# A change to a kernel

A Trainium2 kernel in Tile. Each change is traced through the code before it is run; then its result is given, and at the end why.

## The inputs

From the reference program:

~~~python
kernel_name = 'mk_seq_preln_d1_jaxref_r4_7d0c1f'
~~~

The reference program's inputs, by name, type and shape:

~~~text
L0_attn_dense: float32 [4, 1024, 256]
L0_attn_adj_rows: int32 [32768]
L0_attn_adj_cols: int32 [32768]
L0_attn_adj_vals: float32 [32768]
L0_attn_wq: float32 [256, 64]
L0_attn_wk: float32 [256, 64]
L0_attn_wv_w: float32 [256, 256]
L0_attn_wv_b: float32 [256]
L0_attn_qkv_w: float32 [256, 1536]
L0_attn_out_w: float32 [512, 256]
L0_attn_out_b: float32 [256]
L0_attn_conv_w: float32 [8, 1, 33, 1]
L0_ffn_Wr: float32 [8, 256]
L0_ffn_W1: float32 [8, 1024, 256]
L0_ffn_W2: float32 [8, 256, 1024]
L0_ffn_W3: float32 [8, 1024, 256]
~~~

## The kernel

This version passes the check below. Parts that the changes do not touch are left out, as marked.

~~~python
from contextlib import ExitStack
import concourse.bass as bass
import concourse.tile as tile
from concourse import bass_isa, mybir
from concourse.masks import make_identity
from concourse._compat import with_exitstack
F32 = mybir.dt.float32
BF16 = mybir.dt.bfloat16
I32 = mybir.dt.int32
AF = mybir.ActivationFunctionType
ALU = mybir.AluOpType
AX = mybir.AxisListType
PSUM = bass.MemoryType.PSUM
DRAM = bass.MemoryType.DRAM
P = 128
B, N, D = 4, 1024, 256
NT = N // P
KD = D // P
H, DH, M = 8, 64, 64
NP = H // 2
GL = P // (N // M)
CK = 33
CW = P + CK - 1
E = 32768
EC = E // P
CC = 88
EG = 8
DQ = 64
PL = 2
REST = 4
KB = 22
NX, FF = 8, 1024
NF = FF // P
NR = NX - 1
REG = B * N
NS = B * N // P + NR
SP = 64
ROWS = NR * REG + 8 * P
PINV = 6
EPS = 1e-5
@with_exitstack
def tile_kernel(
    ctx: ExitStack,
    tc: tile.TileContext,
    dense: bass.AP,
    adj_rows: bass.AP,
    adj_cols: bass.AP,
    adj_vals: bass.AP,
    wq: bass.AP,
    wk: bass.AP,
    wv_w: bass.AP,
    wv_b: bass.AP,
    qkv_w: bass.AP,
    out_w: bass.AP,
    out_b: bass.AP,
    conv_rev: bass.AP,
    wr_t: bass.AP,
    w1_t: bass.AP,
    w2_t: bass.AP,
    w3_t: bass.AP,
    out: bass.AP,
):
    nc = tc.nc
    mm = nc.tensor.matmul
    def pool(name, bufs=1, **kw):
        return tc.tile_pool(name=name, bufs=bufs, **kw)
    const = ctx.enter_context(pool("const"))
    main = ctx.enter_context(pool("main", 8))
    dram = ctx.enter_context(pool("dram", space=DRAM))
    dense_v = dense.rearrange("b (t p) d -> p t b d", p=P)
    out_v = out.rearrange("b (t p) d -> p t b d", p=P)
    x = []
    for t in range(NT):
        xt = main.tile([P, B, D], F32, tag="x", name=f"x{t}")
        nc.sync.dma_start(out=xt, in_=dense_v[:, t])
        x.append(xt)
    ident = const.tile([P, P], F32, name="ident")
    make_identity(nc, ident)
    eps = const.tile([P, 1], F32, name="eps")
    nc.gpsimd.memset(eps, EPS)
    ones = const.tile([P, P], F32, name="ones")
    nc.gpsimd.memset(ones, 1.0)
    iota_i = const.tile([P, P], I32, name="iota_i")
    nc.gpsimd.iota(iota_i, pattern=[[1, P]], base=0, channel_multiplier=0)
    iota = const.tile([P, P], F32, name="iota")
    nc.vector.tensor_copy(iota, iota_i)
    desc = const.tile([P, NX - 1], F32, name="desc")
    nc.vector.tensor_scalar(desc, iota[:, : NX - 1], -1.0, float(NX - 1), ALU.mult, ALU.add)
    identb = const.tile([P, P], BF16, name="identb")
    nc.vector.tensor_copy(identb, ident)
    def norm_stats(xt, t, what):
        mv = main.tile([P, B, 2], F32, tag="mv", name=f"mv{what}{t}", bufs=2)
        for b in range(B):
            st = main.tile([P, 6], F32, tag="st", name=f"st{what}{t}_{b}", bufs=4)
            nc.vector.bn_stats(st, xt[:, b, :])
            nc.vector.bn_aggr(mv[:, b, :], st)
        rstd = main.tile([P, B], F32, tag="rstd" + what, name=f"rstd{what}{t}")
        nmr = main.tile([P, B], F32, tag="nmr" + what, name=f"nmr{what}{t}")
        std = main.tile([P, B], F32, tag="std", name=f"std{what}{t}", bufs=2)
        nc.scalar.activation(std, mv[:, :, 1], AF.Sqrt, bias=eps)
        nc.vector.reciprocal(rstd, std)
        nc.vector.scalar_tensor_tensor(nmr, mv[:, :, 0], -1.0, rstd, ALU.mult, ALU.mult)
        return rstd, nmr
    def evac(i, dst, src, scale=None):
        if i % 2:
            if scale is None:
                nc.scalar.copy(dst, src)
            else:
                nc.scalar.activation(dst, src, AF.Copy, scale=scale)
        elif scale is None:
            nc.vector.tensor_copy(dst, src)
        else:
            nc.vector.tensor_scalar_mul(dst, src, scale)
    stats, scattered = [], []
    xg = const.tile([P, NT, D], F32, name="xg")
    a_d = [dram.tile([N * N, 1], F32, name=f"a_d{i}") for i in range(PL)]
    k_d = dram.tile([N, DQ], F32, name="k_d")
    conv_d = dram.tile([H, P * (CW + 1)], F32, name="conv_d")
    edges_end = ctx.enter_context(ExitStack())
    ed = edges_end.enter_context(pool("edges"))
    row_lo = ed.tile([P, EC], BF16, name="row_lo")
    row_hi = ed.tile([P, EC], BF16, name="row_hi")
    last3 = ed.tile([P, 3, EC], BF16, name="last3")
    lastv = ed.tile([P, NT], F32, name="lastv")
    good = ed.tile([P, NT], F32, name="good")
    qn = ed.tile([P, NT, DQ], F32, name="qn")
    kn = ed.tile([P, NT, DQ], F32, name="kn")
    keys = [ed.tile([P, EC], F32, name=f"key{i}") for i in range(3)]
    packed = [ed.tile([P, CC], F32, name=f"packed{i}") for i in range(3)]
    cell = ed.tile([P, CC], I32, name="cell")
    pval = ed.tile([P, CC], F32, name="pval")
    most = ed.tile([P, 1], F32, name="most")
    over = ed.tile([P, 1], I32, name="over")
    one_lo = ed.tile([P, CC // 4, 32, 4], BF16, name="one_lo")
    one_hi = ed.tile([P, 32, CC], BF16, name="one_hi")
    def split3(dst, src, tmp):
        for i in range(3):
            nc.vector.tensor_copy(dst(i), src)
            if i < 2:
                nc.vector.tensor_tensor(tmp, src, dst(i), ALU.subtract)
                src = tmp
    def edge_keys(et, rows_i, cols_i, vals):
        def wide(name, dt=F32):
            return et.tile([P, EC], dt, name=name, bufs=1)
        place, rf, rin = wide("place", I32), wide("rf"), wide("rin")
        nc.vector.tensor_scalar(place, rows_i, P - 1, None, ALU.bitwise_and)
        nc.vector.tensor_copy(row_lo, place)
# ... lines 148 to 160 left out
        n = et.tile([P, 1], F32, name="n")
# ... lines 162 to 166 left out
        nc.vector.tensor_scalar(mask, rin, -1.0, None, ALU.mult)
        what = rows_i
        nc.vector.scalar_tensor_tensor(what, cf, float(N), rf, ALU.mult, ALU.add)
        for i, key in enumerate(keys):
            if i:
                bits = vals.bitcast(I32)
                if i == 1:
                    nc.vector.tensor_scalar(
                        what, bits, 16, 0xFFFF, ALU.arith_shift_right, ALU.bitwise_and
                    )
                else:
                    nc.vector.tensor_scalar(what, bits, 0xFFFF, None, ALU.bitwise_and)
            nc.vector.tensor_tensor(what, what, place, ALU.bitwise_or)
            nc.vector.tensor_tensor(key.bitcast(I32), what, mask, ALU.bitwise_and)
        nc.vector.tensor_tensor(neg, neg, vals, ALU.mult)
        split3(lambda i: last3[:, i], neg, neg)
    def pick(keys, to):
        for key, s in zip(keys, to):
            nc.vector.max(s, key)
            nc.vector.match_replace(key, s, key, 0.0)
    def value(val, picked, b):
        _, b1, b2 = (s.bitcast(I32) for s in picked)
        nc.vector.tensor_scalar(b, b1, 0xFFFF, 16, ALU.bitwise_and, ALU.logical_shift_left)
        nc.vector.tensor_scalar(val.bitcast(I32), b2, 0xFFFF, None, ALU.bitwise_and)
        nc.vector.tensor_tensor(val.bitcast(I32), val.bitcast(I32), b, ALU.bitwise_or)
    def edge_pack(et, cs):
        w = cs.stop - cs.start
        b, none = et.tile([P, w], I32, name="pb"), et.tile([P, w], F32, name="none")
        first = packed[0][:, cs]
        nc.vector.tensor_scalar(none, first, 0.0, float(N * N), ALU.is_equal, ALU.mult)
        nc.vector.tensor_scalar(b, first.bitcast(I32), N * N - 1, None, ALU.bitwise_and)
        nc.vector.tensor_tensor(cell[:, cs], b, none, ALU.add)
        value(pval[:, cs], [s[:, cs] for s in packed], b)
        for i in range(cs.start, cs.stop):
# ... lines 201 to 206 left out
            if i and i % REST == 0:
                tc.add_manual_dep(
# ... lines 209 to 213 left out
    def edge_hots(et):
        lo, hi = et.tile([P, CC], BF16, name="lo5"), et.tile([P, CC], BF16, name="hi5")
        b = et.tile([P, CC], I32, name="hb")
        none = et.tile([P, CC], F32, name="hnone")
# ... lines 218 to 234 left out
    def edge_last(et, ps, gs):
        for g in gs:
            cs = slice(g * 16, g * 16 + 16)
            oh = et.tile([P, P, 16], BF16, tag="ohl", name=f"ohl{g}")
# ... lines 239 to 241 left out
            hi = et.tile([P, NT, 16], BF16, tag="hil", name=f"hil{g}")
# ... lines 243 to 246 left out
            rt = et.tile([P, 3, NT, 16], BF16, tag="rtl", name=f"rtl{g}")
# ... lines 248 to 252 left out
            pb = ps.tile([P, 512], F32, tag="ps", name=f"pl3_{g}")
# ... lines 254 to 257 left out
            if g:
                add = et.tile([P, NT], F32, tag="ladd", name=f"ladd{g}", bufs=2)
# ... lines 260 to 263 left out
    iota_x = ed.tile([P, P, 16], BF16, name="iota_x")
    nc.vector.tensor_copy(iota_x, iota.unsqueeze(2).to_broadcast([P, P, 16]))
    with ExitStack() as at:
# ... lines 267 to 273 left out
        rows_i = ap.tile([P, EC], I32, name="rows_i", bufs=1)
        cols_i = ap.tile([P, EC], I32, name="cols_i", bufs=1)
        vals = ap.tile([P, EC], F32, name="vals", bufs=1)
        for dst, src in ((rows_i, adj_rows), (cols_i, adj_cols), (vals, adj_vals)):
            nc.scalar.dma_start(out=dst, in_=src.rearrange("(p c) -> p c", c=EC))
        edge_keys(ap, rows_i, cols_i, vals)
        wqkv = hw.tile([P, KD, 3 * H * DH], F32, name="wqkv")
        nc.scalar.dma_start(out=wqkv, in_=qkv_w.rearrange("(k p) f -> p k f", p=P))
        wo = wp.tile([P, NP, D], F32, name="wo")
        nc.scalar.dma_start(out=wo, in_=out_w.rearrange("(c p) d -> p c d", p=P))
        wv_sb = const.tile([P, KD, D], F32, name="wv_sb")
        nc.scalar.dma_start(out=wv_sb, in_=wv_w.rearrange("(k p) d -> p k d", p=P))
        wvb = const.tile([P, D], F32, name="wvb")
        nc.scalar.dma_start(out=wvb, in_=wv_b.partition_broadcast(P))
        outb = const.tile([P, D], F32, name="outb")
        nc.scalar.dma_start(out=outb, in_=out_b.partition_broadcast(P))
        wr_sb = const.tile([P, KD, NX], F32, name="wr_sb")
        nc.scalar.dma_start(out=wr_sb, in_=wr_t.rearrange("(k p) e -> p k e", p=P))
        zero = ap.tile([P, N // 2], F32, name="zero", bufs=1)
# ... lines 293 to 308 left out
        band = wp.tile([P, H, CW], F32, name="band")
# ... lines 310 to 312 left out
        jbd = wp.tile([P, P], F32, name="jbd")
# ... lines 314 to 317 left out
        for c in (7, 15, 13):
            idc[c] = wp.tile([P, P], F32, name=f"id{c}")
            nc.gpsimd.tensor_scalar(idc[c], ident, float(c), None, ALU.mult)
        qbd = hw.tile([P, NP, B, P], F32, name="qbd")
        kbd = hw.tile([P, NP, P], F32, name="kbd")
        xbd = wp.tile([P, NP, P], F32, name="xbd")
        bbd = wp.tile([P, NP, P], F32, name="bbd")
        for z in (qbd, kbd, xbd, bbd):
            nc.gpsimd.memset(z, 0.0)
        d0T = hw.tile([P, KD, N], F32, name="d0T")
        klt = ap.tile([P, NP, B, M], F32, name="klt", bufs=1)
        pT = ap.tile([P, KD, B, M], F32, name="pT", bufs=1)
        rounds = [range(t * CC // 8 // NT, (t + 1) * CC // 8 // NT) for t in range(NT)]
        halves = {5: slice(0, 48), CC // 8 - 1: slice(48, CC)}
        for t in range(NT):
# ... lines 333 to 338 left out
            dt = ap.tile([P, B, D], F32, tag="dt", name=f"dt{t}")
# ... lines 340 to 344 left out
            tt = ap.tile([P, KD, B, P], F32, tag="tt", name=f"dT{t}")
            for k in range(KD):
                pt = ps.tile([P, B, P], F32, tag="ps", name=f"ptr{t}_{k}")
# ... lines 348 to 356 left out
        L = N // M
        for c in range(NP):
            pl = ps.tile([P, 2, B * M], F32, tag="ps", name=f"pl{c}")
# ... lines 360 to 371 left out
        a2 = ap.tile([P, B * NP, M], F32, name="a2", bufs=1)
        rsum = wp.tile([P, B * NP], F32, name="rsum")
        for h2 in range(2):
            pa2 = ps.tile([P, 8, M], F32, tag="ps", name=f"pa2_{h2}")
# ... lines 376 to 378 left out
            mx = ap.tile([P, 8], F32, tag="mx", name=f"mx2_{h2}")
# ... lines 380 to 383 left out
            sm = ap.tile([P, 8], F32, tag="sm", name=f"sm2_{h2}")
# ... lines 385 to 388 left out
        pcs = psw.tile([P, 2, 512], F32, tag="wide", name="pcs")
# ... lines 390 to 393 left out
        rc = wp.tile([P, 2], F32, name="rc")
        nc.vector.tensor_reduce(rc[:, 0:1], rsum, AX.X, ALU.max)
        nc.vector.tensor_reduce(rc[:, 1:2], pcs, AX.XY, ALU.max)
        rcm = wp.tile([P, 2], F32, name="rcm")
        nc.gpsimd.partition_all_reduce(rcm, rc, P, bass_isa.ReduceOp.max)
        isc = wp.tile([P, 1], F32, name="isc")
# ... lines 400 to 407 left out
        def zt(tag, name):
            return (ap if tag == "zT" else hp).tile([P, NP, P], F32, tag=tag, name=name)
        xT = wp.tile([P, NP, P], F32, name="xT")
        pxt = psz.tile([P, NP, P], F32, tag="pz", name="pxt")
# ... lines 412 to 417 left out
        def prod(name, lhsT, rhs):
            pz = psz.tile([P, NP, P], F32, tag="pz", name=name)
            for c in range(NP):
                mm(pz[:, c, :], lhsT=lhsT[:, c, :], rhs=rhs[:, c, :], start=True, stop=True)
            return pz
        def less(dst, c, pz):
            nc.vector.scalar_tensor_tensor(
                dst, pz, -1.0, idc[c].unsqueeze(1).to_broadcast([P, NP, P]), ALU.mult, ALU.add
            )
# ... lines 427 to 441 left out
        v = wp.tile([P, NT, H * DH], F32, name="v")
        for s in range(NT):
            pv = ps.tile([P, 512], F32, tag="ps", name=f"pv{s}")
# ... lines 445 to 450 left out
        for c in range(NP):
            qT = hp.tile([P, N], F32, tag="qT", name=f"qT{c}")
            kT = hp.tile([P, N], F32, tag="kT", name=f"kT{c}", bufs=1)
            for i, dst in ((0, qT), (1, kT)):
                f0 = i * H * DH + c * P
                for n2 in range(2):
                    pq = ps.tile([P, 512], F32, tag="ps", name=f"pq{c}_{i}_{n2}")
# ... lines 458 to 462 left out
            p3 = psw.tile([P, N], F32, tag="wide", name=f"p3_{c}")
# ... lines 464 to 466 left out
            mx3 = hp.tile([P, 1], F32, tag="mx3", name=f"mx3_{c}")
            nc.vector.tensor_reduce(mx3, p3, AX.X, ALU.max, negate=True)
            e3 = hp.tile([P, N], F32, tag="e3", name=f"e3_{c}", bufs=1)
            s3 = hp.tile([P, 1], F32, tag="s3", name=f"s3_{c}")
            nc.scalar.activation(e3, p3, AF.Exp, bias=mx3, accum_out=s3)
            nc.vector.reciprocal(s3, s3)
            e3T = hp.tile([P, NT, P], F32, tag="e3T", name=f"e3T{c}", bufs=1)
            for n2 in range(2):
                pt = ps.tile([P, 4, P], F32, tag="ps", name=f"pt3_{c}_{n2}")
# ... lines 476 to 479 left out
            pb = ps.tile([P, P], F32, tag="ps", name=f"pb{c}")
# ... lines 481 to 486 left out
            at1 = ap.tile([P, N], F32, tag="a1T", name=f"a1T{c}", bufs=NP)
            a1T.append(at1)
            for n2 in range(2):
                p1 = ps.tile([P, 8, M], F32, tag="ps", name=f"p1_{c}_{n2}")
# ... lines 491 to 494 left out
                mx = hp.tile([P, 8], F32, tag="mx", name=f"mx1_{c}_{n2}")
                nc.vector.tensor_reduce(mx, p1, AX.X, ALU.max)
                a1 = hp.tile([P, 8, M], F32, tag="a1", name=f"a1_{c}_{n2}")
                nc.vector.tensor_tensor(a1, p1, mx.unsqueeze(2).to_broadcast([P, 8, M]), ALU.subtract)
                nc.scalar.activation(a1, a1, AF.Exp)
                sm = hp.tile([P, 8], F32, tag="sm", name=f"sm1_{c}_{n2}")
# ... lines 501 to 503 left out
                pt = ps.tile([P, 4, P], F32, tag="ps", name=f"pt1_{c}_{n2}")
# ... lines 505 to 517 left out
        for c in range(NP):
            ot = a1T[c]
            oT.append(ot)
            for n2 in range(2):
                lo, hi = n2 * 512, n2 * 512 + 512
                po = ps.tile([P, 512], F32, tag="ps", name=f"po{c}_{n2}")
                mm(po, lhsT=zb[:, c, :], rhs=a1T[c][:, lo:hi], start=True, stop=False)
                for j in range(2):
                    h = 2 * c + j
                    reach = []
                    for s in range(NT):
                        o0 = s * P - CK // 2
                        a, b = max(o0, lo), min(o0 + CW, hi)
                        if a < b:
                            reach.append((s, a, b, a - o0))
                    for n, (s, a, b, j0) in enumerate(reach):
                        mm(po[64 * j : 64 * j + 64, a - lo : b - lo],
                           lhsT=v[:, s, h * DH : (h + 1) * DH], rhs=band[:, h, j0 : j0 + b - a],
                           start=False, stop=(n == len(reach) - 1))
                evac(n2, ot[:, lo:hi], po)
        for t in range(NT):
            px = ps.tile([P, D], F32, tag="ps", name=f"px{t}")
# ... lines 540 to 543 left out
        wqk = ep.tile([P, KD, P], F32, name="wqk", bufs=1)
        nc.sync.dma_start(out=wqk[:, :, 0:64], in_=wq.rearrange("(k p) d -> p k d", p=P))
        nc.sync.dma_start(out=wqk[:, :, 64:128], in_=wk.rearrange("(k p) d -> p k d", p=P))
        e0T = ep.tile([P, KD, N], F32, name="e0T", bufs=1)
        for t in range(NT):
            rstd, nmr = stats[t]
            e0 = ep.tile([P, D], F32, tag="e0", name=f"e0_{t}", bufs=3)
            nc.vector.tensor_scalar(e0, x[t][:, 0, :], rstd[:, 0:1], nmr[:, 0:1], ALU.mult, ALU.add)
            nc.vector.tensor_tensor(e0, e0, xg[:, t, :], ALU.add)
            pt = ps.tile([P, 512], F32, tag="ps", name=f"pte{t}")[:, 0 : KD * P].rearrange(
# ... lines 554 to 558 left out
        for n2 in range(2):
            ts = slice(n2 * 4, n2 * 4 + 4)
            pq = ps.tile([P, 4, 2 * DQ], F32, tag="ps", name=f"pqk{n2}")
            for i in range(4):
# ... lines 563 to 566 left out
            nc.vector.tensor_scalar_mul(qn[:, ts], pq[:, :, 0:DQ], 0.125)
        nc.sync.dma_start(out=k_d.rearrange("(t p) d -> p t d", p=P), in_=kn)
        pce = ps.tile([P, 512], F32, tag="ps", name="pce")
        for i in range(CC):
            mm(pce[0:32, 0:32], lhsT=one_lo[:, i // 4, :, i % 4], rhs=one_hi[:, :, i],
               start=(i == 0), stop=(i == CC - 1))
        spread = ep.tile([32, 4, P], F32, name="spread", bufs=1)
# ... lines 574 to 578 left out
        edges = wp.tile([32, NT, 4], F32, name="edges")
        nc.vector.tensor_copy(edges.rearrange("p t h -> p (t h)"), pce[0:32, 0:32])
        pn = ps.tile([P, 512], F32, tag="ps", name="pn")
        for h in range(4):
            mm(pn[:, 0:NT], lhsT=spread[:, h, :], rhs=edges[:, :, h], start=(h == 0), stop=False)
        onesb = wp.tile([P, 1], BF16, name="onesb")
        nc.vector.memset(onesb, 1.0)
        av = []
        for c in range(NT):
            av.append(late.tile([P, N], F32, tag="T", name=f"av{c}"))
            for i in range(PL):
                ac = ep.tile([P, N], F32, tag="ac", name=f"ac{c}_{i}") if i else av[c]
                nc.sync.dma_start(out=ac, in_=a_v[i][:, c])
                nz = ep.tile([P, NT, P], BF16, tag="nz", name=f"nz{c}_{i}")
                nc.vector.tensor_scalar(
# ... lines 594 to 600 left out
            for t in range(NT):
                mm(pn[:, t : t + 1], lhsT=nz[:, t, :], rhs=onesb,
                   start=False, stop=(c == NT - 1 and t == NT - 1))
        nc.vector.tensor_scalar(good, pn[:, 0:NT], -0.5, None, ALU.is_gt)
        bad = wp.tile([P, NT], BF16, name="bad")
        nc.vector.tensor_scalar(bad, pn[:, 0:NT], -0.5, None, ALU.is_lt)
        fan = ep.tile([P, 4, 32, 4], BF16, name="fan", bufs=1)
# ... lines 608 to 610 left out
        ptab = ps.tile([P, 512], F32, tag="ps", name="ptab")[:, 0:32].rearrange(
# ... lines 612 to 616 left out
        lane_i = wp.tile([P, 1], I32, name="lane_i")
        nc.gpsimd.iota(lane_i, pattern=[[1, 1]], base=0, channel_multiplier=1)
        nc.vector.tensor_scalar(lane_i, lane_i, 3, None, ALU.bitwise_and)
        lane = wp.tile([P, 1], F32, name="lane")
        nc.vector.tensor_copy(lane, lane_i)
        col4 = wp.tile([P, 4], F32, name="col4")
        nc.vector.tensor_scalar(col4, iota[:, 0:4], lane, None, ALU.is_equal)
        table = ep.tile([P, 4, 32], BF16, name="table", bufs=1)
# ... lines 625 to 628 left out
        lo_t = ep.tile([P, CC // 4, P], BF16, name="lo_t", bufs=1)
        for g in range(0, CC // 4, 8):
            n = min(8, CC // 4 - g)
            pt = ps.tile([P, 8, P], BF16, tag="ps", name=f"plo{g}")
# ... lines 633 to 637 left out
        hit = ep.tile([P, CC], F32, name="hit", bufs=1)
        for g in range(0, CC, 16):
            n = min(16, CC - g)
            pk = ps.tile([P, 16, 32], F32, tag="ps", name=f"pk{g}")
# ... lines 642 to 645 left out
            hx = ep.tile([P, 16, 32], F32, tag="hx", name=f"hx{g}")
# ... lines 647 to 651 left out
        nbad = wp.tile([P, 1], F32, name="nbad")
        nc.vector.tensor_reduce(nbad, hit, AX.X, ALU.add)
        worst = wp.tile([P, 1], F32, name="worst")
# ... lines 655 to 657 left out
        taken = ep.tile([P, CC], I32, name="taken", bufs=1)
        nc.vector.tensor_scalar(taken, hit, -1.0, None, ALU.mult)
        for s3 in packed:
            b = s3.bitcast(I32)
            nc.vector.tensor_tensor(b, b, taken, ALU.bitwise_and)
    rc_ = ctx.enter_context(pool("r", side="right"))
    wpool = ctx.enter_context(pool("w", 2, side="right"))
    ph = ctx.enter_context(pool("ph", 4, space=PSUM))
    po_ = ctx.enter_context(pool("po", 2, space=PSUM))
    pm = ctx.enter_context(pool("pm", 2, space=PSUM))
    latest = [None]
    def load_expert(e, name):
        return load_up(e, name) + (load_down(e, name),)
    def load_up(e, name):
        w1 = wpool.tile([P, KD, FF], F32, tag="w1", name=f"w1_{name}")
        w3 = wpool.tile([P, KD, FF], F32, tag="w3", name=f"w3_{name}")
        for dst, src in ((w1, w1_t), (w3, w3_t)):
            latest[0] = nc.sync.dma_start(
                out=dst, in_=src[e, :, :].rearrange("o (k p) f -> p (o k) f", p=P)
            ).ins
        return w1, w3
    def load_down(e, name):
        w2 = wpool.tile([P, NF, D], F32, tag="w2", name=f"w2_{name}")
        latest[0] = nc.sync.dma_start(
            out=w2, in_=w2_t[e, :, :].rearrange("o (f p) d -> p (o f) d", p=P)
        ).ins
        return w2
    meta_d = dram.tile([ROWS, 4], F32, name="meta_d")
    y_d = dram.tile([B * N, D], F32, name="y_d")
    r_d = dram.tile([B * N, D], F32, name="r_d")
    low = rc_.tile([P, P], F32, name="low")
# ... lines 689 to 693 left out
    tok = rc_.tile([P, NT * B], F32, name="tok")
    own = rc_.tile([P, 1], F32, name="own")
    start = rc_.tile([P, NR], F32, name="start")
    nc.vector.tensor_scalar(start, iota[:, 0:NR], float(REG), None, ALU.mult)
    alpha = const.tile([P, NT], F32, name="alpha")
    nalpha = const.tile([P, NT], F32, name="nalpha")
    val = [None] * NT
    def turned(pl, xt, name):
        tt = pl.tile([P, KD, B, P], F32, tag="tt", name=f"tv{name}", bufs=1)
        for k in range(KD):
            pt = pm.tile([P, B, P], F32, tag="pm", name=f"ptv{name}_{k}")
            for b in range(B):
                nc.tensor.transpose(pt[:, b, :], xt[:, b, k * P : (k + 1) * P], ident)
            evac(k, tt[:, k], pt)
        return tt
    def values(t, tt, ps, tag):
        vt = late.tile([P, B, D], F32, tag="T", name=f"val{t}")
        val[t] = vt
        for b2 in range(2):
            bs = slice(2 * b2, 2 * b2 + 2)
            pv = ps.tile([P, 2, D], F32, tag=tag, name=f"pval{t}_{b2}")
            for i in range(2):
# ... lines 716 to 721 left out
    with ExitStack() as tl:
        sp = tl.enter_context(pool("s", 2))
        tok_i = sp.tile([P, NT * B], I32, name="tok_i", bufs=1)
        nc.gpsimd.iota(tok_i, pattern=[[P, NT], [N, B]], base=0, channel_multiplier=1)
        nc.vector.tensor_copy(tok, tok_i)
        own_i = sp.tile([P, 1], I32, name="own_i", bufs=1)
        nc.gpsimd.iota(own_i, pattern=[[1, 1]], base=0, channel_multiplier=1)
        nc.vector.tensor_copy(own, own_i)
        free = sp.tile([P, ROWS // P // 8, 4], F32, name="free", bufs=1)
        nc.gpsimd.memset(free, 0.0)
        nc.gpsimd.memset(free[:, :, 1:2], float(1 << 20))
        for rows in meta_d.rearrange("(q p c) w -> q p c w", q=8, p=P):
            nc.gpsimd.dma_start(out=rows, in_=free)
        w_all = load_expert(slice(0, 1), "a")
        def dot(dst, g):
            m = sp.tile([P, NT, DQ], F32, tag="m", name="m")
            nc.vector.tensor_tensor(m, g, qn, ALU.mult)
            nc.vector.tensor_reduce(dst, m, AX.X, ALU.add)
        def direct(keys, name, acc, first, last):
            def some(what, dt=F32):
                return sp.tile([P, EG], dt, tag="d" + what, name=f"d{what}{name}")
            picked = [some(f"p{i}") for i in range(3)]
            pick(keys, picked)
            b0 = picked[0].bitcast(I32)
            b, col, dv, lo, hi = some("b", I32), some("c", I32), some("v"), some("l"), some("h")
            nc.vector.tensor_scalar(col, b0, 10, N - 1, ALU.logical_shift_right, ALU.bitwise_and)
            kg = sp.tile([P, EG, DQ], F32, tag="kg", name=f"kg{name}")
            for i in range(EG):
                nc.gpsimd.indirect_dma_start(
                    out=kg[:, i, :], out_offset=None, in_=k_d,
                    in_offset=bass.IndirectOffsetOnAxis(ap=col[:, i : i + 1], axis=0),
                )
            value(dv, picked, b)
            nc.vector.tensor_scalar(b, b0, P - 1, None, ALU.bitwise_and)
            nc.vector.tensor_copy(lo, b)
            nc.vector.tensor_scalar(b, b0, 7, NT - 1, ALU.logical_shift_right, ALU.bitwise_and)
            nc.vector.tensor_copy(hi, b)
            oh = sp.tile([P, EG, P], F32, tag="oh", name=f"oh{name}")
            shape = [P, EG, P]
            nc.vector.tensor_tensor(
                oh, lo.unsqueeze(2).to_broadcast(shape), iota.unsqueeze(1).to_broadcast(shape),
                ALU.is_equal,
            )
            hv = sp.tile([P, EG, NT], F32, tag="hv", name=f"hv{name}")
            shape = [P, EG, NT]
            nc.vector.tensor_tensor(
                hv, hi.unsqueeze(2).to_broadcast(shape),
                iota[:, 0:NT].unsqueeze(1).to_broadcast(shape), ALU.is_equal,
            )
            nc.vector.tensor_tensor(hv, hv, dv.unsqueeze(2).to_broadcast(shape), ALU.mult)
            for i in range(EG):
                kv = sp.tile([P, NT, DQ], F32, tag="kv", name=f"kv{name}_{i}")
# ... lines 774 to 778 left out
                mm(acc, lhsT=oh[:, i, :], rhs=kv,
                   start=(first and i == 0), stop=(last and i == EG - 1))
        ar = sp.tile([P, NT], F32, name="ar", bufs=1)
        term = sp.tile([P, NT], F32, name="term", bufs=1)
        lastk = sp.tile([P, P], F32, name="lastk", bufs=1)
        nc.vector.tensor_copy(lastk, ident[:, P - 1 : P].to_broadcast([P, P]))
        pg = ph.tile([P, NT, DQ], F32, tag="ph", name="pg")
        for c in range(NT):
            for t in range(NT):
                mm(pg[:, t, :], lhsT=av[c][:, t * P : (t + 1) * P], rhs=kn[:, c, :],
                   start=(c == 0 and t == 0), stop=(c == NT - 1 and t == NT - 1))
        pk = pm.tile([P, 512], F32, tag="pm", name="pkl")
        mm(pk[:, 0:DQ], lhsT=lastk, rhs=kn[:, NT - 1, :], start=True, stop=True)
# ... lines 792 to 796 left out
        pg = ph.tile([P, NT, DQ], F32, tag="ph", name="pg_bad")
# ... lines 798 to 800 left out
        for t in range(2):
            rstd, nmr = stats[t]
            ln = sp.tile([P, B, D], F32, tag="ln", name=f"ln{t}", bufs=1)
# ... lines 804 to 808 left out
            values(t, turned(sp, ln, f"e{t}"), ph, "ph")
        beyond = nc.values_load(over[0:1, 0:1], min_val=0, max_val=EC)
        with tc.If(beyond > 0):
            pg = ph.tile([P, NT, DQ], F32, tag="ph", name="pg_more")
            more = [packed] * (CC // EG - 1) + [keys] * ((EC - CC) // EG)
            for i, ks in enumerate(more):
                direct(ks, f"m{i}", pg, i == 0, i == len(more) - 1)
            dot(term, pg)
            nc.vector.tensor_tensor(ar, ar, term, ALU.add)
        am = sp.tile([P, 1], F32, name="am", bufs=1)
        nc.vector.tensor_reduce(am, ar, AX.X, ALU.max)
        amx = sp.tile([P, 1], F32, name="amx", bufs=1)
        nc.gpsimd.partition_all_reduce(amx, am, P, bass_isa.ReduceOp.max)
        nc.vector.tensor_scalar_mul(amx, amx, -1.0)
        asum = sp.tile([P, 1], F32, name="asum", bufs=1)
        nc.scalar.activation(alpha, ar, AF.Exp, bias=amx, accum_out=asum)
        pt = pm.tile([P, 512], F32, tag="pm", name="ptot")
        mm(pt[:, 0:1], lhsT=ones, rhs=asum, start=True, stop=True)
        rtot = sp.tile([P, 1], F32, name="rtot", bufs=1)
# ... lines 828 to 830 left out
    edges_end.close()
    hpool = ctx.enter_context(pool("h"))
    tp = ctx.enter_context(pool("t"))
    yT, gates = [None] * NT, [None] * NT
    run = [start]
    def place(t, sel, gate):
        seen = tp.tile([P, B + 1, NR], F32, tag="seen", name=f"seen{t}", bufs=2)
        pt = pm.tile([P, 512], F32, tag="pm", name=f"ppl{t}")
        w = B * NR
        sv = sel.rearrange("p b e -> p (b e)")
        mm(pt[:, 0:w], lhsT=low, rhs=sv, start=True, stop=True)
        mm(pt[:, w : 2 * w], lhsT=ones, rhs=sv, start=True, stop=True)
        before = pt[:, 0:w].rearrange("p (b e) -> p b e", b=B)
# ... lines 844 to 847 left out
        nxt = main.tile([P, NR], F32, tag="run", name=f"run{t}", bufs=2)
        nc.vector.tensor_copy(nxt, seen[:, B, :])
        run.append(nxt)
        at = tp.tile([P, B, NR], F32, tag="at", name=f"at{t}", bufs=2)
        nc.vector.tensor_tensor(at, before, seen[:, 0:B, :], ALU.add)
        nc.vector.tensor_tensor(at, at, sel, ALU.mult)
        pf = tp.tile([P, B], F32, tag="pf", name=f"pf{t}", bufs=2)
        nc.vector.tensor_reduce(pf, at, AX.X, ALU.add)
        pos = tp.tile([P, B], I32, tag="pos", name=f"pos{t}", bufs=2)
        nc.vector.tensor_copy(pos, pf)
        info = tp.tile([P, B, 4], F32, tag="info", name=f"info{t}", bufs=2)
        tv = tok[:, t * B : t * B + B].unsqueeze(2)
        nc.vector.tensor_copy(info[:, :, 0:1], tv)
        nc.vector.tensor_copy(info[:, :, 1:2], tv)
        nc.vector.tensor_copy(info[:, :, 2:3], gate)
        nc.vector.tensor_copy(info[:, :, 3:4], tv)
        for b in range(B):
            nc.gpsimd.indirect_dma_start(
                out=meta_d, out_offset=bass.IndirectOffsetOnAxis(ap=pos[:, b : b + 1], axis=0),
                in_=info[:, b, :], in_offset=None,
            )
    def prologue(t):
        rstd, nmr = stats[t]
        xt = x[t]
        enc = tp.tile([P, B, D], F32, tag="enc", name=f"enc{t}", bufs=2)
        sig = tp.tile([P, B, D], F32, tag="sig", name=f"sig{t}", bufs=2)
        u = tp.tile([P, B, D], F32, tag="u", name=f"u{t}", bufs=2)
        for b in range(B):
            nc.scalar.activation(
                enc[:, b, :], xt[:, b, :], AF.Identity, bias=nmr[:, b : b + 1], scale=rstd[:, b : b + 1]
            )
        if val[t] is None:
            values(t, turned(tp, enc, t), pm, "pm")
        nc.vector.tensor_tensor(
            enc, enc, xg[:, t, :].unsqueeze(1).to_broadcast([P, B, D]), ALU.add
        )
        for b2 in range(2):
            bs = slice(2 * b2, 2 * b2 + 2)
            nc.scalar.activation(sig[:, bs, :], val[t][:, bs, :], AF.Sigmoid, scale=nalpha[:, t : t + 1])
            nc.vector.scalar_tensor_tensor(
# ... lines 888 to 894 left out
        y = tp.tile([P, B, D], F32, tag="enc", name=f"y{t}", bufs=2)
        for b in range(B):
            nc.scalar.activation(
                y[:, b, :], xt[:, b, :], AF.Identity, bias=nmr2[:, b : b + 1], scale=rstd2[:, b : b + 1]
            )
        nc.sync.dma_start(out=y_d.rearrange("(b t p) d -> p t b d", b=B, p=P)[:, t], in_=y)
        yt = late.tile([P, KD, B, P], F32, tag="T", name=f"yT{t}")
        yT[t] = yt
        for k in range(KD):
            pt = pm.tile([P, B, P], F32, tag="pm", name=f"pty{t}_{k}")
# ... lines 905 to 907 left out
        plg = pm.tile([P, 512], F32, tag="pm", name=f"plg{t}")[:, 0 : B * NX].rearrange(
# ... lines 909 to 914 left out
        def small(name, w):
            return tp.tile([P, B, w], F32, tag=name, name=f"{name}{t}")
        def bc(a, w):
            return a.to_broadcast([P, B, w])
        mx, sm = small("gmx", 1), small("gsm", 1)
        p, eq, best = small("gp", NX), small("geq", NX - 1), small("gbest", 1)
# ... lines 921 to 936 left out
        g = main.tile([P, B, 1], F32, tag="gates", name=f"gates{t}")
# ... lines 938 to 940 left out
    def slots():
        def row(name, w=NR, dt=F32):
            return rc_.tile([P, w], dt, name=name)
        n, ni, ns, si, so = row("n"), row("ni", NR, I32), row("ns"), row("si"), row("so")
        nc.vector.tensor_tensor(n, run[-1], start, ALU.subtract)
        nc.vector.tensor_scalar(ni, n, float(P - 1), None, ALU.add)
        nc.vector.tensor_scalar(ni, ni, 7, None, ALU.arith_shift_right)
        nc.vector.tensor_copy(ns, ni)
        nc.vector.tensor_tensor_scan(si, ones[:, 0:NR], ns, 0.0, ALU.mult, ALU.add)
        nc.vector.tensor_tensor(so, si, ns, ALU.subtract)
        ge, ef, off, bf = row("ge"), row("ef", 1), row("off"), row("bf", 1)
        bi = row("bi", 1, I32)
        nc.vector.tensor_scalar(ge, so, own, None, ALU.is_le)
        nc.vector.tensor_reduce(ef, ge, AX.X, ALU.add)
        nc.vector.tensor_scalar(ef, ef, -1.0, None, ALU.add)
        nc.vector.tensor_scalar(ge, iota[:, 0:NR], ef, None, ALU.is_equal)
        nc.vector.scalar_tensor_tensor(off, start, 1.0 / P, so, ALU.mult, ALU.subtract)
        nc.vector.tensor_tensor(ge, ge, off, ALU.mult)
        nc.vector.tensor_reduce(bf, ge, AX.X, ALU.add)
        nc.vector.tensor_tensor(bf, bf, own, ALU.add)
        nc.vector.tensor_scalar(bf, bf, float(ROWS // P - 1), None, ALU.min)
        nc.vector.tensor_copy(bi, bf)
        mg = rc_.tile([SP, P, 4], F32, name="mg")
        nc.gpsimd.indirect_dma_start(
            out=mg.rearrange("s p w -> s (p w)"), out_offset=None,
            in_=meta_d.rearrange("(c p) w -> c (p w)", p=P),
            in_offset=bass.IndirectOffsetOnAxis(ap=bi[0:SP, :], axis=0),
        )
        gs = rc_.tile([P, NS, NR], F32, name="gs")
        shape = [P, NS, NR]
        nc.vector.tensor_tensor(
            gs, iota[:, 0:NS].unsqueeze(2).to_broadcast(shape),
            so.unsqueeze(1).to_broadcast(shape), ALU.is_ge,
        )
        es = row("es", NS)
        nc.vector.tensor_reduce(es, gs, AX.X, ALU.add)
        tab = row("tab", NS, I32)
        nc.vector.tensor_copy(tab, es)
        pt = pm.tile([P, 512], F32, tag="pm", name="pmg")
        for w in range(3):
            nc.tensor.transpose(pt[:, w * SP : (w + 1) * SP], mg[:, :, w], ident[0:SP, 0:SP])
        ids = rc_.tile([P, 2, SP], I32, name="ids")
        nc.vector.tensor_copy(ids.rearrange("p w s -> p (w s)"), pt[:, 0 : 2 * SP])
        gate = row("gate", SP)
        nc.scalar.copy(gate, pt[:, 2 * SP : 3 * SP])
        return tab, ids, gate
    def up(t, hs, fs):
        w1, w3, _ = w_all
        rhs = yT[t].rearrange("p k b n -> p k (b n)")
        for f in fs:
            pa = ph.tile([P, 512], F32, tag="ph", name=f"pa{t}_{f}")
            pb = ph.tile([P, 512], F32, tag="ph", name=f"pb{t}_{f}")
            for dst, w in ((pa, w1), (pb, w3)):
                for k in range(KD):
                    mm(dst, lhsT=w[:, k, f * P : (f + 1) * P], rhs=rhs[:, k, :],
                       start=(k == 0), stop=(k == KD - 1))
            sa = tp.tile([P, 512], F32, tag="sa", name=f"sa{t}_{f}", bufs=3)
            nc.scalar.activation(sa, pa, AF.Silu)
            ht = hpool.tile([P, 512], F32, tag="h", name=f"h{t}_{f}", bufs=12)
            nc.vector.tensor_tensor(ht, sa, pb, ALU.mult)
            hs.append(ht)
    def down(t, hs, w2):
        for b in range(B):
            po = po_.tile([P, D], F32, tag="po", name=f"po{t}_{b}")
            for f in range(NF):
                mm(po, lhsT=hs[f][:, b * P : (b + 1) * P], rhs=w2[:, f, :],
                   start=(f == 0), stop=(f == NF - 1))
            nc.vector.scalar_tensor_tensor(
                x[t][:, b, :], po, gates[t][:, b, :], x[t][:, b, :], ALU.mult, ALU.add
            )
    def finish(t):
        rt = tp.tile([P, B, D], F32, tag="u", name=f"r{t}", bufs=2)
        nc.sync.dma_start(out=rt, in_=r_d.rearrange("(b t p) d -> p t b d", b=B, p=P)[:, t])
        nc.vector.tensor_tensor(x[t], x[t], rt, ALU.add)
        nc.sync.dma_start(out=out_v[:, t], in_=x[t])
    def slot_expert(s):
        with tc.issue_after(latest[0]):
            return bass.ds(nc.sync.value_load(tab[0:1, s : s + 1], min_val=1, max_val=NR), 1)
    def slot_rows(s):
        ys = tp.tile([P, D], F32, tag="ys", name=f"ys{s}", bufs=4)
        nc.gpsimd.indirect_dma_start(
            out=ys, out_offset=None, in_=y_d,
            in_offset=bass.IndirectOffsetOnAxis(ap=ids[:, 0, s : s + 1], axis=0),
        )
        return ys
    def slot_in(s, ys):
        pt = pm.tile([P, KD, P], F32, tag="pm", name=f"pys{s}")
        for k in range(KD):
            nc.tensor.transpose(pt[:, k, :], ys[:, k * P : (k + 1) * P], ident)
        yst = tp.tile([P, KD, P], F32, tag="yst", name=f"yst{s}", bufs=2)
        evac(s, yst, pt)
        return yst
    def slot_up(s, w, yst, half):
        w1, w3 = w
        fs = slice(half * 512, half * 512 + 512)
        pa = ph.tile([P, 512], F32, tag="ph", name=f"sa{s}_{half}")
        pb = ph.tile([P, 512], F32, tag="ph", name=f"sb{s}_{half}")
        for dst, wt in ((pa, w1), (pb, w3)):
            for k in range(KD):
                mm(dst, lhsT=yst[:, k, :], rhs=wt[:, k, fs], start=(k == 0), stop=(k == KD - 1))
        sa = tp.tile([P, 512], F32, tag="sa", name=f"ssa{s}_{half}", bufs=3)
        nc.scalar.activation(sa, pa, AF.Silu)
        h = hpool.tile([P, 512], F32, tag="h", name=f"sh{s}_{half}", bufs=12)
        nc.vector.tensor_tensor(h, sa, pb, ALU.mult)
        return h
    def slot_turn(s, h, half):
        pt = pm.tile([P, 512], F32, tag="pm", name=f"pht{s}_{half}")
        for i in range(4):
            nc.tensor.transpose(pt[:, i * P : (i + 1) * P], h[:, i * P : (i + 1) * P], ident)
        ht = hpool.tile([P, 512], F32, tag="h", name=f"sht{s}_{half}", bufs=12)
        evac(half, ht, pt)
        return ht
    def slot_down(s, w2, hts):
        po = po_.tile([P, D], F32, tag="po", name=f"spo{s}")
        for f in range(NF):
            i = f % 4
            mm(po, lhsT=hts[f // 4][:, i * P : (i + 1) * P], rhs=w2[:, f, :],
               start=(f == 0), stop=(f == NF - 1))
        ot = tp.tile([P, D], F32, tag="ot", name=f"ot{s}", bufs=2)
        nc.vector.tensor_scalar(ot, po, gate[:, s : s + 1], None, ALU.mult)
        nc.gpsimd.indirect_dma_start(
            out=r_d, out_offset=bass.IndirectOffsetOnAxis(ap=ids[:, 1, s : s + 1], axis=0),
            in_=ot, in_offset=None, bounds_check=B * N - 1, oob_is_err=False,
        )
    prologue(0)
    done = 0
    last = None
    for t in range(NT // 2):
        hs = []
        up(t, hs, range(0, 2))
        if last is not None:
            down(*last)
        for _ in range(3):
            if done + 1 < NT:
                done += 1
                prologue(done)
        up(t, hs, range(2, NF))
        last = (t, hs, w_all[2])
    tab, ids, gate = slots()
    rows = {s: slot_rows(s) for s in range(3)}
    who = slot_expert(0)
    w13 = {0: load_up(who, "s0")}
    w2s = {0: load_down(who, "s0")}
    down(*last)
    yst = slot_in(0, rows.pop(0))
    prev = None
    for s in range(NS):
        if s + 3 < NS:
            rows[s + 3] = slot_rows(s + 3)
        if s + 1 < NS:
            nxt = slot_expert(s + 1)
            w13[s + 1] = load_up(nxt, f"s{s + 1}")
        if s:
            w2s[s] = load_down(who, f"s{s}")
        h0 = slot_up(s, w13[s], yst, 0)
        if prev is not None:
            prev[1].append(slot_turn(prev[0], prev[2], 1))
        h1 = slot_up(s, w13.pop(s), yst, 1)
        t0 = slot_turn(s, h0, 0)
        if s + 1 < NS:
            yst = slot_in(s + 1, rows.pop(s + 1))
            who = nxt
        if prev is not None:
            slot_down(prev[0], w2s.pop(prev[0]), prev[1])
        prev = (s, [t0], h1)
    w_all = load_expert(slice(0, 1), "b")
    last = None
    for t in range(NT // 2, NT):
        hs = []
        up(t, hs, range(0, 2))
        if last is None:
            prev[1].append(slot_turn(prev[0], prev[2], 1))
            slot_down(prev[0], w2s.pop(prev[0]), prev[1])
            for i in range(NT // 2):
                finish(i)
        else:
            down(*last)
            finish(last[0])
        up(t, hs, range(2, NF))
        last = (t, hs, w_all[2])
    down(*last)
    finish(last[0])
def kernel(**inputs):
    import numpy as np
    import concourse.bacc as bacc
    from concourse.bass_utils import run_bass_kernel_spmd
    a = {k: np.asarray(v) for k, v in inputs.items()}
    at, ff = "L0_attn_", "L0_ffn_"
    given = {
        "dense": a[at + "dense"],
        "adj_rows": a[at + "adj_rows"],
        "adj_cols": a[at + "adj_cols"],
        "adj_vals": a[at + "adj_vals"],
        "wq": a[at + "wq"],
        "wk": a[at + "wk"],
        "wv_w": a[at + "wv_w"],
        "wv_b": a[at + "wv_b"],
        "qkv_w": a[at + "qkv_w"],
        "out_w": a[at + "out_w"],
        "out_b": a[at + "out_b"],
        "conv_rev": a[at + "conv_w"][:, 0, ::-1, 0],
        "wr_t": a[ff + "Wr"].T,
        "w1_t": a[ff + "W1"].transpose(0, 2, 1),
        "w2_t": a[ff + "W2"].transpose(0, 2, 1),
        "w3_t": a[ff + "W3"].transpose(0, 2, 1),
    }
    nc = bacc.Bacc("TRN2", target_bir_lowering=False, num_devices=1)
    arrays, args = {}, []
    for name, v in given.items():
        v = np.ascontiguousarray(v)
        arrays[f"in_{name}"] = v
        args.append(nc.dram_tensor(f"in_{name}", v.shape, mybir.dt.from_np(v.dtype), kind="ExternalInput").ap())
    args.append(nc.dram_tensor("out_0", (B, N, D), F32, kind="ExternalOutput").ap())
    with tile.TileContext(nc) as tc:
        tile_kernel(tc, *args)
    r = run_bass_kernel_spmd(nc, [arrays], core_ids=[0])
    return r.results[0]["out_0"]
~~~

## The check

Each version is built for the chip and then run in the instruction-level simulator with its race detector on. The run must end, and the outputs must be finite and agree with the reference within bounds. A version can fail by a data race, a semaphore race, a deadlock, NaN or inf, wrong values, a read of memory that it has not written, or a refusal by the build. The simulator fills memory that was never written with NaN and refuses most reads of bytes that still belong to an earlier tile. Tile gives a tile its slot at its first write; tiles of one tag take their slots in the order in which the code first writes them, while other ready work may be reordered; a deadlock over slots is found when the kernel is built.

## Change 1, to the kernel above

~~~diff
--- before.py
+++ after.py
@@ -1,4 +1,4 @@
-from contextlib import ExitStack
+from contextlib import ExitStack, nullcontext
 import concourse.bass as bass
 import concourse.tile as tile
 from concourse import bass_isa, mybir
@@ -35,6 +35,7 @@
 REG = B * N
 NS = B * N // P + NR
 SP = 64
+TAIL = (34, 36)
 ROWS = NR * REG + 8 * P
 PINV = 6
 EPS = 1e-5
@@ -684,7 +685,7 @@
         return w2
     meta_d = dram.tile([ROWS, 4], F32, name="meta_d")
     y_d = dram.tile([B * N, D], F32, name="y_d")
-    r_d = dram.tile([B * N, D], F32, name="r_d")
+    e_d = dram.tile([B * N, D], F32, name="e_d")
     low = rc_.tile([P, P], F32, name="low")
     nc.gpsimd.memset(low, 1.0)
     nc.gpsimd.affine_select(
@@ -974,6 +975,8 @@
         )
         es = row("es", NS)
         nc.vector.tensor_reduce(es, gs, AX.X, ALU.add)
+        full = row("full", 1, I32)
+        nc.vector.tensor_copy(full, si[:, NR - 1 : NR])
         tab = row("tab", NS, I32)
         nc.vector.tensor_copy(tab, es)
         pt = pm.tile([P, 512], F32, tag="pm", name="pmg")
@@ -983,7 +986,7 @@
         nc.vector.tensor_copy(ids.rearrange("p w s -> p (w s)"), pt[:, 0 : 2 * SP])
         gate = row("gate", SP)
         nc.scalar.copy(gate, pt[:, 2 * SP : 3 * SP])
-        return tab, ids, gate
+        return tab, ids, gate, full
     def up(t, hs, fs):
         w1, w3, _ = w_all
         rhs = yT[t].rearrange("p k b n -> p k (b n)")
@@ -1008,18 +1011,15 @@
             nc.vector.scalar_tensor_tensor(
                 x[t][:, b, :], po, gates[t][:, b, :], x[t][:, b, :], ALU.mult, ALU.add
             )
-    def finish(t):
-        rt = tp.tile([P, B, D], F32, tag="u", name=f"r{t}", bufs=2)
-        nc.sync.dma_start(out=rt, in_=r_d.rearrange("(b t p) d -> p t b d", b=B, p=P)[:, t])
-        nc.vector.tensor_tensor(x[t], x[t], rt, ALU.add)
-        nc.sync.dma_start(out=out_v[:, t], in_=x[t])
+    def keep(t):
+        nc.sync.dma_start(out=e_d.rearrange("(b t p) d -> p t b d", b=B, p=P)[:, t], in_=x[t])
     def slot_expert(s):
-        with tc.issue_after(latest[0]):
+        with tc.issue_after(latest[0]) if latest[0] is not None else nullcontext():
             return bass.ds(nc.sync.value_load(tab[0:1, s : s + 1], min_val=1, max_val=NR), 1)
-    def slot_rows(s):
-        ys = tp.tile([P, D], F32, tag="ys", name=f"ys{s}", bufs=4)
+    def slot_rows(s, what, src):
+        ys = tp.tile([P, D], F32, tag=what, name=f"{what}{s}", bufs=4)
         nc.gpsimd.indirect_dma_start(
-            out=ys, out_offset=None, in_=y_d,
+            out=ys, out_offset=None, in_=src,
             in_offset=bass.IndirectOffsetOnAxis(ap=ids[:, 0, s : s + 1], axis=0),
         )
         return ys
@@ -1057,69 +1057,79 @@
             mm(po, lhsT=hts[f // 4][:, i * P : (i + 1) * P], rhs=w2[:, f, :],
                start=(f == 0), stop=(f == NF - 1))
         ot = tp.tile([P, D], F32, tag="ot", name=f"ot{s}", bufs=2)
-        nc.vector.tensor_scalar(ot, po, gate[:, s : s + 1], None, ALU.mult)
+        nc.vector.scalar_tensor_tensor(
+            ot, po, gate[:, s : s + 1], sofar.pop(s), ALU.mult, ALU.add
+        )
         nc.gpsimd.indirect_dma_start(
-            out=r_d, out_offset=bass.IndirectOffsetOnAxis(ap=ids[:, 1, s : s + 1], axis=0),
+            out=out_rows, out_offset=bass.IndirectOffsetOnAxis(ap=ids[:, 1, s : s + 1], axis=0),
             in_=ot, in_offset=None, bounds_check=B * N - 1, oob_is_err=False,
         )
     prologue(0)
-    done = 0
     last = None
-    for t in range(NT // 2):
+    for t in range(NT):
         hs = []
         up(t, hs, range(0, 2))
         if last is not None:
             down(*last)
-        for _ in range(3):
-            if done + 1 < NT:
-                done += 1
-                prologue(done)
-        up(t, hs, range(2, NF))
-        last = (t, hs, w_all[2])
-    tab, ids, gate = slots()
-    rows = {s: slot_rows(s) for s in range(3)}
-    who = slot_expert(0)
-    w13 = {0: load_up(who, "s0")}
-    w2s = {0: load_down(who, "s0")}
-    down(*last)
-    yst = slot_in(0, rows.pop(0))
-    prev = None
-    for s in range(NS):
-        if s + 3 < NS:
-            rows[s + 3] = slot_rows(s + 3)
-        if s + 1 < NS:
-            nxt = slot_expert(s + 1)
-            w13[s + 1] = load_up(nxt, f"s{s + 1}")
-        if s:
-            w2s[s] = load_down(who, f"s{s}")
-        h0 = slot_up(s, w13[s], yst, 0)
-        if prev is not None:
-            prev[1].append(slot_turn(prev[0], prev[2], 1))
-        h1 = slot_up(s, w13.pop(s), yst, 1)
-        t0 = slot_turn(s, h0, 0)
-        if s + 1 < NS:
-            yst = slot_in(s + 1, rows.pop(s + 1))
-            who = nxt
-        if prev is not None:
-            slot_down(prev[0], w2s.pop(prev[0]), prev[1])
-        prev = (s, [t0], h1)
-    w_all = load_expert(slice(0, 1), "b")
-    last = None
-    for t in range(NT // 2, NT):
-        hs = []
-        up(t, hs, range(0, 2))
-        if last is None:
-            prev[1].append(slot_turn(prev[0], prev[2], 1))
-            slot_down(prev[0], w2s.pop(prev[0]), prev[1])
-            for i in range(NT // 2):
-                finish(i)
+            keep(last[0])
+        if t + 1 < NT:
+            prologue(t + 1)
         else:
-            down(*last)
-            finish(last[0])
+            tab, ids, gate, full = slots()
+            rows = {s: slot_rows(s, "ys", y_d) for s in range(3)}
+            who = slot_expert(0)
+            w13 = {0: load_up(who, "s0")}
+            w2s = {0: load_down(who, "s0")}
         up(t, hs, range(2, NF))
         last = (t, hs, w_all[2])
     down(*last)
-    finish(last[0])
+    keep(last[0])
+    out_rows = out.rearrange("b n d -> (b n) d")
+    sofar = {}
+    def ready(s):
+        who = slot_expert(s)
+        if s not in rows:
+            rows[s] = slot_rows(s, "ys", y_d)
+        w13[s] = load_up(who, f"s{s}")
+        w2s[s] = load_down(who, f"s{s}")
+        return slot_in(s, rows.pop(s)), who
+    def run_slots(ss, end, yst, who):
+        prev = None
+        for s in ss:
+            if s + 3 < end and s + 3 not in rows:
+                rows[s + 3] = slot_rows(s + 3, "ys", y_d)
+            sofar[s] = slot_rows(s, "xs", e_d)
+            if s + 1 < end:
+                nxt = slot_expert(s + 1)
+                if s + 1 not in rows:
+                    rows[s + 1] = slot_rows(s + 1, "ys", y_d)
+                w13[s + 1] = load_up(nxt, f"s{s + 1}")
+            if s not in w2s:
+                w2s[s] = load_down(who, f"s{s}")
+            h0 = slot_up(s, w13[s], yst, 0)
+            if prev is not None:
+                prev[1].append(slot_turn(prev[0], prev[2], 1))
+            h1 = slot_up(s, w13.pop(s), yst, 1)
+            t0 = slot_turn(s, h0, 0)
+            if s + 1 < end:
+                yst = slot_in(s + 1, rows.pop(s + 1))
+                who = nxt
+            if prev is not None:
+                slot_down(prev[0], w2s.pop(prev[0]), prev[1])
+            prev = (s, [t0], h1)
+        prev[1].append(slot_turn(prev[0], prev[2], 1))
+        slot_down(prev[0], w2s.pop(prev[0]), prev[1])
+        return yst, who
+    used = nc.values_load(full[0:1, 0:1], min_val=B * N // P, max_val=NS)
+    yst = slot_in(0, rows.pop(0))
+    ends = TAIL + (NS,)
+    yst, who = run_slots(range(TAIL[0]), TAIL[1], yst, who)
+    for i, lo in enumerate(TAIL):
+        with tc.If(used > lo):
+            latest[0] = None
+            if i:
+                yst, who = ready(lo)
+            yst, who = run_slots(range(lo, ends[i + 1]), ends[i + 1], yst, who)
 def kernel(**inputs):
     import numpy as np
     import concourse.bacc as bacc
~~~

### Trace

1. Hunks, in order.
- Import of `nullcontext`; `TAIL = (34, 36)`.
- DRAM tile `r_d` becomes `e_d`, [4096, 256].
- `slots` adds `full`, an I32 copy of `si[:, 6:7]`.
- `finish` is replaced by `keep`: `x[t]` goes to `e_d`.
- `slot_expert` skips `issue_after` when `latest[0]` is None.
- `slot_rows` takes a tag and a source; new tag `xs`, 4 slots of 1 KiB per partition in pool `t`.
- `slot_down` adds `sofar.pop(s)` and scatters to `out_rows`.
- The dense loop runs t = 0..7 with one `prologue` per trip; `slots()` and the first loads move into t = 7.
- `ready`, `run_slots`, `values_load` of `full`, two `tc.If` blocks. Tags `w1`, `w3`, `w2` (2), `ys` (4), `yst` (2), `h` (12), `ph`, `pm`, `po`.

2. Constants. NS = 4096/128 + 7 = 39, `ends` = (34, 36, 39). Calls: `run_slots(range(34), 36)`, then `range(34, 36)` with end 36 under `used > 34`, then `range(36, 39)` with end 39 under `used > 36`. Blocks needed are the sum of ceil(n/128) over 7 experts; with every token placed once this lies in 32..38, inside `min_val=32, max_val=39`. The lines of `prologue` and `place` that form `sel` are left out.

3. Names. `full` is written by `tensor_copy` in `slots` before `values_load`. `out_rows`, `sofar`, `rows`, `w13`, `w2s` are bound before `run_slots` is called. `ids` and `gate` are closed over and bound at t = 7.

4. Values. Before: out = x after `down`, plus gate·po. After: `ot = po * gate + xs`, with `xs` gathered from `e_d` at `ids[:, 0, s]`, the token row (b·1024 + t·128 + p by the `tok_i` iota), the layout `keep` writes. All eight `keep` calls are traced before the first `xs` gather, so Tile orders them. Free `meta_d` rows give id 0 for the gather and 1<<20 for the scatter, which `bounds_check` drops. Operands: one PSUM tensor `po`, one SBUF tensor, a pointer scalar, all fp32 from partition 0; the Trainium skill, PSUM — Partial Sum Buffer, allows a VectorE instruction one tensor input from PSUM. Slots at or beyond `used` carry only free rows or the clamp row, so skipping them drops no token.

5. Dense loop, weights. `w_all` holds one slot each of `w1`, `w3`, `w2`. At t = 7 `load_up(who, "s0")` and `load_down` take the second slots at once. `w1_s1` needs `w1_a`, whose last reader is `up(7, hs, range(2, NF))`, traced earlier and independent of it. No cycle. Tag `h`: during t, 8 tiles of t−1 plus 2 of t are 10 ≤ 12; `down` then frees 8.

6. Tag `T` in `late`: `val[t]` and `yT[t]` are now produced one trip at a time and `yT[t]` is released after `up(t)`, so fewer are live than when `prologue` ran three ahead. The pool's `bufs` is left out.

7. First call, trips 0..33. s = 0: `rows` holds 1, 2; gathers ys3, xs0; loads w13[1]; `0 in w2s`. s = 1: `w2s[0]` still held, `w2_s1` needs the slot of `w2_a`, freed by the final `down`. s = 2: `w2_s2` needs `w2_s0`, read by `slot_down(0)` in trip 1. Is a popped index reloaded? Only `s` itself is tested, and `w2s[s]` is absent for s ≥ 1. `xs`: xs(s) is read in trip s+1, so two or three live of 4.

8. End of the first call, end = 36. s = 32: 35 < 36, ys35 is gathered. s = 33: 36 < 36 is false; 34 < 36, so `slot_expert(34)`, `load_up` of s34 and `slot_in(34, rows.pop(34))` run. Left live outside any `If`: `yst34`, `w1_s34`, `w3_s34`, `ys35`, and the register behind `who`. Each of these tiles has readers only inside the first `If`.

9. First `If`, s = 34. Traced: xs34; `slot_expert(35)` without the edge; `35 in rows`; `load_up` writes `w1_s35`, `w3_s35`; `w2_s34` uses `who` from outside. `w1` has 2 slots: `w1_s33` is finished before the block, `w1_s34` is live. `w1_s35` takes the slot of s33. `slot_in(35)` writes `yst35`: `yst33` is finished, `yst34` live, 2 slots suffice. s = 35: 36 < 36 is false, no further `w1` or `yst`. `w2_s34` and `w2_s35` take the slots of s32 and s33, both read outside. `ys`: no new tile inside, since 37 < 36 is false. So even if the outer tiles are released only when the whole block ends, no tag needs a third tile inside: `w1`, `w3`, `yst` count one outer plus one inner. `xs34`, `xs35`, `ot34`, `ot35` fit their tags.

10. Skipped first block. With used ≤ 34, `w1_s34`, `yst34`, `ys35` are written and never read. used > 36 implies used > 34, so the second block never runs alone. It takes nothing from the first: `ready(36)` makes a new `who`, ys36, w13[36], w2s[36], yst36, and overwrites the returned `yst`, `who`.

11. Second `If`. `ready(36)`, then s = 36: 39 < 39 false; xs36; ys37 through `s + 1 not in rows`; `w1_s37` (two live with s36); `36 in w2s`. s = 37: ys38, `w1_s38` needs `w1_s36`, last read by `slot_up(36, …, 1)` in the earlier trip; `w2_s37` beside `w2_s36`. s = 38: `w2_s38` waits for `slot_down(36)`, traced in trip 37, which needs nothing later on SP. All these tiles are born and released inside the block.

12. Removed edge. `latest[0] = None` drops only a NoSync edge to an instruction outside the block; the block is scheduled as a unit after it. `load_up` then sets `latest[0]` again, so later `value_load`s are held behind an inner load. Beside `used`, at most `who` and `nxt` are live as expert registers.

13. DRAM ordering. Scatters to `out_rows` all name the whole output; the Trainium skill, DMA: Bandwidth & Descriptors, says the same queue does not order two DMAs, so order rests on Tile's write-after-write tracking, which held the scatters to `r_d`. `out` is an external tensor, not a pool tile, and overlapping whole-tensor writes to it are new; real rows are disjoint between slots and dropped rows write nothing. Removed with `finish`: reads of `r_d`, and the `out_v` stores, now replaced by scatters covering each placed token once. Duplicate indices in one scatter are only the out-of-bounds 1<<20.

14. Space. `xs` adds 4096 bytes per partition to `t`, `full` a padded row; tag `u` remains through `prologue`. The total cannot be formed, as the `late` pool is left out. This stays a small risk of refusal.

15. Weighing. No printed line gives a certain fault. Possible ones, by first met: SBUF space at build, a slot wait across the first `If`, scatters to the external output. The riskiest access is the read of `w1_s34`, `yst34`, `ys35` inside `tc.If(used > 34)`; `if s + 1 < end` with end = 36 closes it by keeping one inner tile each for `w1`, `w3` and `yst`, and `ready(lo)` makes the second block self-contained. The forecast is a pass.

Verdict before the run: it passes the check (chance of passing: 66 in 100).

### Result

The version passed the check. It also gave the right result on a Trainium2 chip.

## Why change 1 passed

A near version deadlocked:

~~~text
DeadlockException: Deadlock detected!
Tile w1_s37_10301 (needed by I-10287, BassTileConditionalBlock from kernel.py::1116) is waiting for a slot of tag 'w1' of pool 'w' (bufs=2); all of that tag's slots are held by w1_s34_10054, w1_s36_10207.
If the tiles on a line above must be live at the same time, raise bufs= for their tag or give some of them another tag.
  line 1153, in kernel: with tile.TileContext(nc) as tc:
~~~

From that version to this one:

~~~diff
--- before.py
+++ after.py
@@ -1087,12 +1087,21 @@
     out_rows = out.rearrange("b n d -> (b n) d")
     sofar = {}
-    def run_slots(ss, yst, who):
+    def ready(s):
+        who = slot_expert(s)
+        if s not in rows:
+            rows[s] = slot_rows(s, "ys", y_d)
+        w13[s] = load_up(who, f"s{s}")
+        w2s[s] = load_down(who, f"s{s}")
+        return slot_in(s, rows.pop(s)), who
+    def run_slots(ss, end, yst, who):
         prev = None
         for s in ss:
-            if s + 3 < NS:
+            if s + 3 < end and s + 3 not in rows:
                 rows[s + 3] = slot_rows(s + 3, "ys", y_d)
             sofar[s] = slot_rows(s, "xs", e_d)
-            if s + 1 < NS:
+            if s + 1 < end:
                 nxt = slot_expert(s + 1)
+                if s + 1 not in rows:
+                    rows[s + 1] = slot_rows(s + 1, "ys", y_d)
                 w13[s + 1] = load_up(nxt, f"s{s + 1}")
             if s not in w2s:
@@ -1103,5 +1112,5 @@
             h1 = slot_up(s, w13.pop(s), yst, 1)
             t0 = slot_turn(s, h0, 0)
-            if s + 1 < NS:
+            if s + 1 < end:
                 yst = slot_in(s + 1, rows.pop(s + 1))
                 who = nxt
@@ -1114,10 +1123,12 @@
     used = nc.values_load(full[0:1, 0:1], min_val=B * N // P, max_val=NS)
     yst = slot_in(0, rows.pop(0))
-    with ExitStack() as tail:
-        for lo, hi in zip((0,) + TAIL, TAIL + (NS,)):
-            if lo:
-                tail.enter_context(tc.If(used > lo))
-                latest[0] = None
-            yst, who = run_slots(range(lo, hi), yst, who)
+    ends = TAIL + (NS,)
+    yst, who = run_slots(range(TAIL[0]), TAIL[1], yst, who)
+    for i, lo in enumerate(TAIL):
+        with tc.If(used > lo):
+            latest[0] = None
+            if i:
+                yst, who = ready(lo)
+            yst, who = run_slots(range(lo, ends[i + 1]), ends[i + 1], yst, who)
 def kernel(**inputs):
     import numpy as np
~~~

The tight place is tag `w1` (`bufs=2`), where a tile loaded ahead crosses into a `tc.If`. At s = 33, `if s + 1 < end:` with end = 36 loads `w1_s34` outside, and the first block reads it. The message shows the rule: `w1_s34` was still named as a holder when `w1_s37` wanted a slot, although its readers lie in trip 34. So a tile made outside a conditional block and read inside likely keeps its slot until that whole block ends. The rule comes from the message.

In the near version `tail.enter_context(tc.If(used > lo))` nested the second block in the first, and `if s + 1 < NS:` prefetched across both edges. At s = 36, `w1_s34` was held by the outer block, `w1_s36` was live for the inner one, and `w1_s37` needed a third slot. The build found this deadlock.

Here the blocks are siblings under `with tc.If(used > lo):`. With `end` = 36, trip 35 loads nothing ahead, so the first block adds only `w1_s35` beside `w1_s34`. `ready(lo)` loads `w1_s36` inside the second block, where s36, s37 and s38 rotate through two slots.

The trace in hindsight. Step 9 decided it: under the worst case, release at block end, it counted one outer and one inner tile for `w1`, `w3` and `yst`. Steps 10 and 11 closed the second block through `ready(36)`.



Steps 2 and 6 rested on left-out lines (`sel`, the `bufs` of `late`). Step 13 assumed Tile orders scatters to the external `out`. The pass settles the SBUF space of step 14 and the slot waits, and the race detector raised nothing on `out_rows`. The chip run separately gave the right result. Which `tc.If` blocks were taken is not shown.

To carry over. When the tail of a prefetching loop moves under `tc.If`, count per tag every tile made outside a block and read inside it as held until that block ends, nested blocks included. Add the tiles made inside that must be live at the same time as these; if the sum is more than `bufs`, the build deadlocks.
